# A change to a kernel

A Trainium2 kernel in Tile. Each change is traced through the code before it is run; then its result is given, and at the end why.

## The inputs

From the reference program:

~~~python
kernel_name = 'mk_conv_attn_hybrid_d4_conv_nhwc128_c1eae9'
~~~

The reference program's inputs, by name, type and shape:

~~~text
x: float32 [2, 64, 64, 128]
L0_conv_W_in: float32 [512, 128]
L0_conv_conv_w: float32 [256, 1, 3, 3]
L0_conv_conv_b: float32 [256]
L0_conv_x_proj_w: float32 [4, 40, 256]
L0_conv_dt_proj_w: float32 [4, 256, 8]
L0_conv_dt_proj_b: float32 [4, 256]
L0_conv_A_logs: float32 [1024, 16]
L0_conv_Ds: float32 [1024]
L0_conv_ln_w: float32 [256]
L0_conv_ln_b: float32 [256]
L0_conv_W_out: float32 [128, 256]
L1_conv_kernel: float32 [3, 3, 128, 128]
L1_conv_bias: float32 [128]
L1_conv_offset_w: float32 [3, 3, 128, 18]
L1_conv_offset_b: float32 [18]
L2_attn_W_in: float32 [128, 512]
L2_attn_W_delta: float32 [256, 256]
L2_attn_W_B: float32 [256, 256]
L2_attn_W_C: float32 [256, 256]
L2_attn_W_out: float32 [256, 128]
L2_attn_A: float32 [256, 256]
L2_attn_D: float32 [256]
L2_ffn_sigma: float32 [16]
L2_ffn_phi: float32 [4096, 16]
L2_ffn_M_u: float32 [4, 3, 128, 128]
L2_ffn_M_phi_plus: float32 [4, 16, 128, 128]
L2_ffn_M_phi_minus: float32 [4, 16, 128, 128]
L2_ffn_log_weights: float32 [4]
L2_ffn_gumbel: float32 [4]
L3_attn_Wq: float32 [128, 128]
L3_attn_bq: float32 [128]
L3_attn_Wk: float32 [128, 128]
L3_attn_bk: float32 [128]
L3_attn_Wv: float32 [128, 128]
L3_attn_bv: float32 [128]
L3_ffn_gate_w: float32 [64, 128]
L3_ffn_gate_b: float32 [64]
L3_ffn_weight1: float32 [64, 129, 512]
L3_ffn_weight2: float32 [64, 513, 128]
~~~

## The kernel

This version passes the check below. Parts that the changes do not touch are left out, as marked.

~~~python
from contextlib import ExitStack
import numpy as np
import concourse.bass as bass
import concourse.tile as tile
from concourse import mybir
from concourse.masks import make_identity
F32 = mybir.dt.float32
I32 = mybir.dt.int32
BF16 = mybir.dt.bfloat16
AF = mybir.ActivationFunctionType
ALU = mybir.AluOpType
AX = mybir.AxisListType
PSUM = bass.MemoryType.PSUM
DRAM = bass.MemoryType.DRAM
P = 128
B, HH, WW, C = 2, 64, 64, 128
# ... lines 17 to 19 left out
N = 512
PV = dict(conv_w=(0, 18), conv_b=(18, 2), dt_b=(20, 8), a_log=(28, 128), ds=(156, 8), ln_w=(164, 2), ln_b=(166, 2), bq=(168, 1), gate_b=(169, 1))
NPV = 170
RV = dict(offset_b=(0, 18), bias1=(18, 128), bkv=(146, 256), log_w=(402, 4), gumbel=(406, 4), sigma=(410, 16))
NRV = 426
PAD = 512
NPHI = PAD + L // 2
TS = 67
class Ctx:
# ... lines 29 to 40 left out
    def v(self, name):
        at, n = PV[name]
        return self.pv[:, at : at + n]
    def r(self, name):
        at, n = RV[name]
        return self.rv[:, at : at + n]
    def copy(self, out, in_):
        self.turn ^= 1
        if self.turn:
            self.nc.vector.tensor_copy(out, in_)
        else:
            self.nc.scalar.copy(out, in_)
def rsqrt(nc, pool, out, var, eps, shape, tag):
    v = pool.tile(shape, F32, name=f"{tag}_v", tag=f"{tag}_v")
    s = pool.tile(shape, F32, name=f"{tag}_s", tag=f"{tag}_s")
    nc.vector.tensor_scalar(v, var, eps, None, ALU.add)
# ... lines 57 to 60 left out
    nc.vector.tensor_scalar(s, s, -0.5, 1.5, ALU.mult, ALU.add)
    nc.vector.tensor_tensor(out, out, s, ALU.mult)
def to_channels(k, ps, out, tile_of, n):
    for g in range(0, n, 4):
# ... lines 65 to 67 left out
        k.copy(out[:, g * P : (g + 4) * P], pt)
def layernorm(k, pool, ps, t0, n, tag, xn=None, xt=None):
# ... lines 70 to 77 left out
    def normalised(i):
        if xn is not None:
# ... lines 80 to 84 left out
    if xt is None:
# ... lines 86 to 89 left out
def groupnorm(k, pool, ps, gmat, xt, tag):
# ... lines 91 to 103 left out
    nc.vector.tensor_tensor(q, q, mv[:, 1:2], ALU.add)
# ... lines 105 to 114 left out
def layer0(k):
    tc, nc, ins, X = k.tc, k.nc, k.ins, k.X
    T = N
    NC = L // T
    with ExitStack() as es:
        enter = es.enter_context
        cst = enter(tc.tile_pool(name="l0c", bufs=1))
        big = enter(tc.tile_pool(name="l0b", bufs=1))
        dr = enter(tc.tile_pool(name="l0d", bufs=1, space=DRAM))
# ... lines 124 to 129 left out
        for a in (0, 32, 64):
            nc.vector.tensor_copy(sel[a : a + 16], k.ident[a : a + 16, a : a + 16].unsqueeze(2).to_broadcast([16, 16, P]))
# ... lines 132 to 136 left out
        nc.scalar.activation(an.rearrange("p a n -> p (a n)"), k.v("a_log"), AF.Exp)
        nc.vector.tensor_scalar(an, an, -1.0, None, ALU.mult)
        dd = cst.tile([P, 8, P], F32, name="dd")
        for i in range(8):
            nc.vector.tensor_scalar(dd[:, i, :], k.ident, k.v("ds")[:, i : i + 1], None, ALU.mult)
# ... lines 142 to 144 left out
        for b in range(B):
            Xb = X[:, b * NTB : (b + 1) * NTB, :]
            with ExitStack() as e2:
                pre = e2.enter_context(tc.tile_pool(name=f"l0p{b}", bufs=1))
                wk = e2.enter_context(tc.tile_pool(name=f"l0w{b}", bufs=3))
                ps = e2.enter_context(tc.tile_pool(name=f"l0ps{b}", bufs=6, space=PSUM))
# ... lines 151 to 167 left out
                for h in range(2):
                    xp = pre.tile([P, 66, 66], F32, name="xp", bufs=2)
                    zero_frame(nc, xp)
                    for q in range(8):
                        px = ps.tile([P, N], F32, name="px", tag="ps")
                        nc.tensor.matmul(px, w_in[:, h * P : (h + 1) * P], xt[:, q * N : (q + 1) * N], start=True, stop=True)
                        k.copy(xp[:, 1 + 8 * q : 9 + 8 * q, 1:65], px.rearrange("p (h w) -> p h w", w=WW))
                    for q in range(8):
                        pc = ps.tile([P, N], F32, name="pc", tag="ps")
                        for t in range(9):
                            ky, kx = divmod(t, 3)
                            nc.tensor.matmul(pc, dw[:, h * 9 + t, :], xp[:, 8 * q + ky : 8 * q + ky + 8, kx : kx + WW], start=t == 0, stop=t == 8)
                        nc.scalar.activation(U[:, h, q * N : (q + 1) * N], pc, AF.Silu, bias=k.v("conv_b")[:, h : h + 1])
            with ExitStack() as e2:
                ch = e2.enter_context(tc.tile_pool(name=f"l0h{b}", bufs=2))
                sm = e2.enter_context(tc.tile_pool(name=f"l0s{b}", bufs=1))
                wk = e2.enter_context(tc.tile_pool(name=f"l0k{b}", bufs=3))
                bcp = e2.enter_context(tc.tile_pool(name=f"l0e{b}", bufs=2, space=DRAM))
                ps = e2.enter_context(tc.tile_pool(name=f"l0ys{b}", bufs=1, space=PSUM))
                pc_ = e2.enter_context(tc.tile_pool(name=f"l0yc{b}", bufs=1, space=PSUM))
                pa = e2.enter_context(tc.tile_pool(name=f"l0ya{b}", bufs=4, space=PSUM))
                py = e2.enter_context(tc.tile_pool(name=f"l0yp{b}", bufs=1, space=PSUM))
                stt = sm.tile([P, 16, 2], F32, name="stt")
                def prologue(kk, c, got):
                    uc = ch.tile([P, 2, T], F32, name="uc")
                    for h in range(2):
                        if kk % 2:
                            src = U[:, h, :].rearrange("p (g i w j) -> p w g j i", g=4, i=16, w=4)[:, c // 2, 2 * (c % 2) : 2 * (c % 2) + 2]
                            for g in range(2):
                                nc.scalar.copy(uc[:, h, g * 256 : (g + 1) * 256].rearrange("p (j i) -> p j i", j=16), src[:, g])
                        else:
                            src = U[:, h, (c // 2) * 1024 : (c // 2 + 1) * 1024].rearrange("p (i w j) -> p w i j", i=16, w=4)
                            for g in range(2):
                                nc.scalar.copy(uc[:, h, g * 256 : (g + 1) * 256].rearrange("p (i j) -> p i j", i=16), src[:, 2 * (c % 2) + g])
# ... lines 202 to 207 left out
                    nc.scalar.copy(xd, px)
# ... lines 209 to 211 left out
                    nc.scalar.copy(cs, xd[:80])
# ... lines 213 to 227 left out
                    nc.scalar.copy(cs[32:64], r[32:64])
                    nc.scalar.copy(cs[64:80], r[64:80])
                    nc.scalar.activation(e, e, AF.Exp, scale=-1.0)
# ... lines 231 to 234 left out
                    nc.gpsimd.tensor_tensor(dt, dt, e, ALU.add)
                    nc.scalar.copy(cs[64:80], r[64:80])
                    nc.scalar.activation(e, u, AF.Ln)
                    yield
                    nc.gpsimd.tensor_scalar(u, u, -1.0, None, ALU.add)
# ... lines 240 to 242 left out
                    nc.gpsimd.tensor_tensor(dt, dt, e, ALU.add)
                    yield
                    nc.gpsimd.tensor_tensor(du, dt, uc, ALU.mult)
                    got.append((uc, bc, cs, dt, du))
                todo = [(kk, ci) for kk in (0, 2, 1, 3) for ci in range(NC)]
                at = lambda i: (todo[i][0], NC - 1 - todo[i][1] if todo[i][0] >= 2 else todo[i][1])
                ready = []
                for _ in prologue(*at(0), ready):
# ... lines 251 to 259 left out
                def add_up(kk, c, yp):
                    for h in range(2):
                        if kk % 2:
                            o = Y[:, h, :].rearrange("p (i w) -> p w i", w=WW)[:, 8 * c : 8 * (c + 1), :]
                            nc.vector.tensor_tensor(o, yp[:, h, :].rearrange("p (w i) -> p w i", w=8), o, ALU.add)
                        else:
                            o = Y[:, h, c * T : (c + 1) * T]
                            if kk == 0:
                                nc.scalar.copy(o, yp[:, h, :])
                            else:
                                nc.vector.tensor_tensor(o, yp[:, h, :], o, ALU.add)
                with tc.manual_schedule():
                    rows, pcn, last, save = spread(ready[0][1], 0), c_row(ready[0][2], 0), None, None
                    for it, (kk, ci) in enumerate(todo):
                        c = at(it)[1]
                        uc, bc, cs, dt, du = ready.pop()
                        steps = prologue(*at(it + 1), ready) if it + 1 < len(todo) else iter(())
                        s_ = slice(None, None, -1) if kk >= 2 else slice(None)
                        for n in range(16):
                            if n % 4 == 0:
                                br = rows
                            S = wk.tile([P, 2, T], F32, name="S", bufs=4)
                            nc.gpsimd.tensor_tensor(S, du, br[:, n % 4, :].unsqueeze(1).to_broadcast([P, 2, T]), ALU.mult)
                            for h in range(2):
                                dA = pa.tile([P, T], F32, name="dA")
                                nc.scalar.activation(dA, dt[:, h, :], AF.Exp, scale=an[:, kk * 2 + h, n : n + 1])
                                init = 0.0 if ci == 0 else stt[:, n, h : h + 1]
                                nc.vector.tensor_tensor_scan(S[:, h, s_], dA[:, s_], S[:, h, s_], init, ALU.mult, ALU.add)
                            if save is not None:
                                nc.scalar.copy(*save)
                                save = None
                            if ci < NC - 1:
                                save = stt[:, n, :], (S[:, :, 0] if kk >= 2 else S[:, :, T - 1])
                            if n == 0:
                                if last is not None:
# ... lines 295 to 300 left out
                            nc.vector.tensor_tensor(M, S, pcn.unsqueeze(1).to_broadcast([P, 2, T]), ALU.mult)
                            next(steps, None)
                            if n == 14:
                                for _ in steps:
# ... lines 305 to 307 left out
                            elif ready:
                                pcn = c_row(ready[0][2], 0)
                            if n % 4 == 2:
                                if n < 14:
                                    rows = spread(bc, n // 4 + 1)
                                elif ready:
                                    rows = spread(ready[0][1], 0)
# ... lines 315 to 317 left out
            with ExitStack() as e2:
                wk = e2.enter_context(tc.tile_pool(name=f"l0f{b}", bufs=2))
                ps = e2.enter_context(tc.tile_pool(name=f"l0fs{b}", bufs=6, space=PSUM))
                for q in range(8):
                    s = slice(q * N, (q + 1) * N)
# ... lines 323 to 336 left out
                    for h in range(2):
                        o = Y[:, h, s]
                        nc.vector.scalar_tensor_tensor(o, o, k.v("ln_w")[:, h : h + 1], rs, ALU.mult, ALU.mult)
                        nc.vector.scalar_tensor_tensor(o, o, k.v("ln_b")[:, h : h + 1], zt[:, h, :], ALU.add, ALU.mult)
# ... lines 341 to 345 left out
                    nc.vector.tensor_tensor(o, po.rearrange("p (a c) -> p a c", c=C), o, ALU.add)
def zero_table(k, pool, table):
    nc = k.nc
    row = B * TS * 4
    z = pool.tile([P, row], F32, name="zero")
    nc.gpsimd.memset(z, 0.0)
    flat = table.rearrange("a c -> (a c)").rearrange("(p g f) -> p g f", p=P, f=row)
    nc.gpsimd.dma_start(out=flat, in_=z.unsqueeze(1).to_broadcast([P, TS, row]))
def layer1(k, table):
    tc, nc, ins, X = k.tc, k.nc, k.ins, k.X
    with ExitStack() as es:
        enter = es.enter_context
        cst = enter(tc.tile_pool(name="l1c", bufs=1))
# ... lines 359 to 362 left out
        with ExitStack() as e2:
            pre = e2.enter_context(tc.tile_pool(name="l1p", bufs=1))
            ps = e2.enter_context(tc.tile_pool(name="l1ps", bufs=6, space=PSUM))
# ... lines 366 to 372 left out
            for b in range(B):
# ... lines 374 to 380 left out
                for g in range(0, NTB, 4):
# ... lines 382 to 384 left out
                    k.copy(xk[:, g : g + 4, :].rearrange("p a c -> p (a c)"), pt)
                cells = table[b * TS * TS : (b + 1) * TS * TS, :].rearrange("(y x) c -> y x c", x=TS)
                for j in range(4):
                    dy, dx = divmod(j, 2)
# ... lines 389 to 393 left out
                for q in range(8):
                    po = ps.tile([P, N], F32, name="po1", tag="ps")
                    for t in range(9):
                        ky, kx = divmod(t, 3)
                        nc.tensor.matmul(po[:18, :], w_o[:, t, :], xp[:, 8 * q + ky : 8 * q + ky + 8, kx : kx + WW], start=t == 0, stop=t == 8)
                    k.copy(ot[:, q * N : (q + 1) * N], po[:18, :])
                for g in range(0, NTB, 16):
# ... lines 401 to 403 left out
                    nc.vector.tensor_tensor(
                        off[:, b * NTB + g : b * NTB + g + 16, :],
                        pt[:, : 16 * 18].rearrange("p (a o) -> p a o", o=18),
                        k.r("offset_b").unsqueeze(1).to_broadcast([P, 16, 18]),
                        ALU.add,
# ... lines 409 to 416 left out
            for a in range(2):
                nc.vector.tensor_tensor(pt, base[:, a], offs[:, a], ALU.add)
# ... lines 419 to 423 left out
                nc.vector.tensor_scalar(rest[:, a], frac[:, a], -1.0, 1.0, ALU.mult, ALU.add)
                nc.vector.tensor_scalar(cell[:, a], tf, -2.0, 64.0, ALU.max, ALU.min)
            for b in range(B):
                s = slice(b * NTB, (b + 1) * NTB)
                nc.vector.tensor_scalar(cell[:, 0, s], cell[:, 0, s], float(TS), float((b * TS + 2) * TS + 2), ALU.mult, ALU.add)
            nc.vector.tensor_tensor(tf, cell[:, 0], cell[:, 1], ALU.add)
# ... lines 430 to 434 left out
        with ExitStack() as e2:
            gp = e2.enter_context(tc.tile_pool(name="l1g", bufs=3))
            wk = e2.enter_context(tc.tile_pool(name="l1w", bufs=2))
            ps = e2.enter_context(tc.tile_pool(name="l1gs", bufs=6, space=PSUM))
            po_ = e2.enter_context(tc.tile_pool(name="l1go", bufs=2, space=PSUM))
            for t in range(NT):
# ... lines 441 to 449 left out
                nc.vector.tensor_tensor(
                    V,
                    G.rearrange("p o (q c) -> p (o q) c", c=C),
                    wt[:, t * 9 : (t + 1) * 9, :].rearrange("p o q -> p (o q)").unsqueeze(2).to_broadcast([P, 36, C]),
# ... lines 454 to 456 left out
                for g, n in ((0, 4), (4, 4), (8, 1)):
# ... lines 458 to 461 left out
                    nc.scalar.copy(vt[:, g * P : (g + n) * P], pv[:, : n * P])
# ... lines 463 to 466 left out
                nc.vector.tensor_tensor(X[:, t, :], po, X[:, t, :], ALU.add)
def norm_tokens(k, rs, sh):
    tc, nc, X = k.tc, k.nc, k.X
    with tc.tile_pool(name="l2n", bufs=1) as pre:
# ... lines 471 to 478 left out
def mixing_weights(k, dr, es):
# ... lines 480 to 482 left out
    cst = es.enter_context(tc.tile_pool(name="f2c", bufs=1))
    wp = es.enter_context(tc.tile_pool(name="f2w", bufs=2))
    def work():
# ... lines 486 to 490 left out
        nc.vector.tensor_tensor(y4, k.r("log_w"), k.r("gumbel"), ALU.add)
        nc.vector.tensor_reduce(one[:, 0:1], y4, AX.X, ALU.max)
        nc.vector.tensor_scalar(y4, y4, one[:, 0:1], None, ALU.subtract)
        nc.scalar.activation(y4, y4, AF.Exp)
        nc.vector.tensor_reduce(one[:, 0:1], y4, AX.X, ALU.add)
        nc.vector.reciprocal(one[:, 1:2], one[:, 0:1])
        nc.vector.tensor_scalar(y4, y4, one[:, 1:2], None, ALU.mult)
        nc.vector.tensor_reduce(one[:, 0:1], y4, AX.X, ALU.max)
        nc.vector.tensor_scalar(h4, y4, one[:, 0:1], None, ALU.is_equal)
        nc.vector.tensor_copy(t4[:, 0:1], h4[:, 0:1])
        for i in range(1, 4):
            nc.vector.tensor_tensor(t4[:, i : i + 1], t4[:, i - 1 : i], h4[:, i : i + 1], ALU.max)
        for i in range(3, 0, -1):
            nc.vector.tensor_tensor(h4[:, i : i + 1], t4[:, i : i + 1], t4[:, i - 1 : i], ALU.subtract)
        nc.vector.tensor_tensor(w4, h4, y4, ALU.subtract)
        nc.vector.tensor_tensor(w4, w4, y4, ALU.add)
        sg = cst.tile([P, 16], F32, name="sg")
        rt = cst.tile([P, 16], F32, name="rt")
        iv = cst.tile([P, 16], F32, name="iv")
        src = k.r("sigma")
        for i in range(2):
            nc.scalar.activation(rt, src, AF.Sqrt)
            nc.vector.tensor_scalar(iv, rt, 1e-30, None, ALU.max)
            nc.vector.reciprocal(iv, iv)
            nc.vector.tensor_tensor(iv, iv, src, ALU.mult)
            nc.vector.tensor_tensor(iv, iv, rt, ALU.add)
            nc.vector.tensor_scalar(sg, iv, 0.5, None, ALU.mult)
            src = sg
        def segments(out, m):
            nc.vector.tensor_scalar(out[:, 3], m[:, 0], w4[:, 0:1], None, ALU.mult)
            for i in range(1, 4):
                nc.vector.scalar_tensor_tensor(out[:, 3 - i], m[:, i], w4[:, i : i + 1], out[:, 4 - i], ALU.mult, ALU.add)
        mu = cst.tile([P, 4, 3 * C], F32, name="mu")
        nc.sync.dma_start(out=mu.rearrange("d i (t e) -> d i t e", e=C), in_=ins["mu2"].rearrange("i t d e -> d i t e"))
        mus = cst.tile([P, 4, 3 * C], F32, name="mus")
        segments(mus, mu)
        nc.sync.dma_start(out=mdr.rearrange("g d e -> d g e"), in_=mus)
        for f in range(16):
            m = wp.tile([P, 4, 2, C], F32, name="m")
            nc.sync.dma_start(out=m[:, :, 0, :], in_=ins["mpp2"][:, f].rearrange("i d e -> d i e"))
            nc.sync.dma_start(out=m[:, :, 1, :], in_=ins["mpm2"][:, f].rearrange("i d e -> d i e"))
            s = wp.tile([P, 4, 2, C], F32, name="smf")
            segments(s, m)
            nc.vector.tensor_scalar(s, s, sg[:, f : f + 1], None, ALU.mult)
            w = wp.tile([P, 4, 2, C], F32, name="wf")
            nc.vector.tensor_tensor(w[:, :, 0], s[:, :, 0], s[:, :, 1], ALU.add)
            nc.vector.tensor_tensor(w[:, :, 1], s[:, :, 0], s[:, :, 1], ALU.subtract)
            nc.sync.dma_start(out=wdr[:, f].rearrange("g d e -> d g e"), in_=w.rearrange("d g l e -> d g (l e)"))
        return wdr, mdr
    return work
def layer2(k, x1, x3, rs, sh, wdr, mdr):
    tc, nc, ins = k.tc, k.nc, k.ins
    T = N
    NB = T // P
    NCH = L // T
    DG = 8
    NG = 256 // DG
    R = 4
    HKW = 2 * (13 * P + DW)
    with ExitStack() as es:
        enter = es.enter_context
        cst = enter(tc.tile_pool(name="l2c", bufs=1))
        gc = enter(tc.tile_pool(name="l2g", bufs=2))
# ... lines 554 to 564 stand in the diff
        nc.sync.dma_start(out=w_in, in_=ins["w_in2"])
        a_t = cst.tile([P, 2, 256], F32, name="a_t")
        w_o = cst.tile([P, 2, C], F32, name="w_o2")
# ... lines 568 to 578 stand in the diff
        ur = cst.tile([P, 2, 16, C], F32, name="ur")
        hk = cst.tile([P, HKW], F32, name="hk")
        halo = cst.tile([P, 2], F32, name="halo")
        def chunk(x, b, c):
            t0 = b * L + c * T
            return x[t0 : t0 + T, :].rearrange("(i p) c -> p i c", p=P)
        def prologue(b, c, got):
            xi = sm.tile([P, NB, C], F32, name="xi", tag="s2")
            nc.sync.dma_start(out=xi, in_=chunk(x1, b, c))
            yield
            yield
            pt = ps.tile([P, N], F32, name="pt", tag="ps")
            for j in range(NB):
                i = b * NTB + c * NB + j
                o = sm.tile([P, C], F32, name="xn", bufs=2)
                nc.scalar.activation(o, xi[:, j, :], AF.Identity, bias=sh[:, i : i + 1], scale=rs[:, i : i + 1])
                nc.tensor.transpose(pt[:, j * P : (j + 1) * P], o, k.ident)
                yield
            xt = sm.tile([P, T], F32, name="xt2", tag="s2")
            nc.scalar.copy(xt, pt)
            xtd = ddr.tile([P, T], F32, name="xtd")
            nc.sync.dma_start(out=xtd, in_=xt)
            yield
            xs = sm.tile([P, 2, N], F32, name="xs", tag="s4")
            for h in range(2):
                px = ps.tile([P, N], F32, name="px2", tag="ps")
                nc.tensor.matmul(px, w_in[:, h * P : (h + 1) * P], xt, start=True, stop=True)
                yield
                nc.scalar.copy(xs[:, h, :], px)
            ea = cst.tile([P, 2, 256], F32, name="ea")
            g = gc.tile([P, 2, T], F32, name="g")
            cv = gc.tile([P, 2, T], F32, name="cv")
            drow = ddr.tile([256, T], F32, name="drow")
            for w_, what in (("w_delta2", 0), ("w_b2", 1), ("w_c2", 2)):
                w = cst.tile([P, 2, 256], F32, name="w")
                nc.sync.dma_start(out=w, in_=ins[w_].rearrange("(a p) c -> p a c", p=P))
                yield
                yield
                if what == 0:
                    pd = ps.tile([P, N], F32, name="pd0", tag="ps")
                    for i in range(2):
                        nc.tensor.matmul(pd[:, :256], xs[:, i, 0:1].to_broadcast([P, P]), w[:, i, :], start=i == 0, stop=i == 1)
                    yield
                    nc.vector.tensor_tensor(ea, a_t, pd[:, :256].unsqueeze(1).to_broadcast([P, 2, 256]), ALU.mult)
                    yield
                    nc.scalar.activation(ea, ea, AF.Exp)
                for h in range(2):
                    pw = ps.tile([P, N], F32, name="pw2", tag="ps")
                    for i in range(2):
                        nc.tensor.matmul(pw, w[:, i, h * P : (h + 1) * P], xs[:, i, :], start=i == 0, stop=i == 1)
                    yield
                    if what == 0:
                        d = sm.tile([P, N], F32, name="d", tag="s2")
                        nc.scalar.copy(d, pw)
                        nc.sync.dma_start(out=drow[h * P : (h + 1) * P, :], in_=d)
                    elif what == 1:
                        nc.vector.tensor_tensor(g[:, h, :], pw, xs[:, h, :], ALU.mult)
                    else:
                        nc.scalar.copy(cv[:, h, :], pw)
            got.append((xtd, g, cv, drow, ea))
        def epilogue(b, c, xtd, zd):
            y = sm.tile([P, NG * NB, DG], F32, name="y2", tag="s4")
            for j in range(4):
                src = bass.AP(zd.tensor, zd.offset + 32 * j * 32 * DG, [[33 * DG, 32], [P * 32 * DG, NG * NB], [1, DG]])
                nc.sync.dma_start(out=y[32 * j : 32 * j + 32], in_=src)
            yv = y.rearrange("p (a q) e -> p q a e", q=NB)
            for q2 in range(0, NB, 2):
                xt = sm.tile([P, 2 * P], F32, name="xt3", tag="s2")
                nc.sync.dma_start(out=xt, in_=xtd[:, q2 * P : (q2 + 2) * P])
                yield
                yield
                pg = ps.tile([P, 2, 256], F32, name="pg", tag="ps")
                for q in range(2):
                    nc.tensor.matmul(pg[:, q, :], xt[:, q * P : (q + 1) * P], w_in[:, 256:512], start=True, stop=True)
                yield
                zt = sm.tile([P, 2, 256], F32, name="zt2", tag="s2")
                nc.scalar.activation(zt, pg, AF.Tanh, scale=0.5)
                yield
                nc.vector.scalar_tensor_tensor(zt, zt, 1.0, pg, ALU.add, ALU.mult)
                yield
                ze = zt.rearrange("p q (a e) -> p q a e", e=DG)
                nc.gpsimd.tensor_tensor(ze, yv[:, q2 : q2 + 2], ze, ALU.mult)
                yield
                yield
                pt = ps.tile([P, N], F32, name="pty", tag="ps")
                for q in range(2):
                    for h in range(2):
                        nc.tensor.transpose(pt[:, (2 * q + h) * P : (2 * q + h + 1) * P], zt[:, q, h * P : (h + 1) * P], k.ident)
                yield
                yt = sm.tile([P, 2, 2, P], F32, name="yt2", tag="s2")
                nc.scalar.copy(yt.rearrange("p q h t -> p (q h t)"), pt)
                yield
                po = ps.tile([P, N], F32, name="po3", tag="ps")
                for q in range(2):
                    for h in range(2):
                        nc.tensor.matmul(po[:, q * P : (q + 1) * P], yt[:, q, h, :], w_o[:, h, :], start=h == 0, stop=h == 1)
                o = sm.tile([P, 2, C], F32, name="xo", tag="s2")
                nc.sync.dma_start(out=o, in_=chunk(x1, b, c)[:, q2 : q2 + 2, :])
                yield
                yield
                yield
                nc.vector.scalar_tensor_tensor(o, po[:, : 2 * P].rearrange("p (a c) -> p a c", c=C), 0.5, o, ALU.mult, ALU.add)
                nc.sync.dma_start(out=chunk(x2, b, c)[:, q2 : q2 + 2, :], in_=o)
        def inputs(b, c, box):
            xu = sm.tile([P, NB, C], F32, name="xu", tag="s2b")
# ... lines 684 to 686 left out
            st = sm.tile([P, NB, 6], F32, name="stf")
            mv = sm.tile([P, NB, 2], F32, name="mvf")
            v = sm.tile([P, NB, 4], F32, name="vf")
            for i in range(NB):
                nc.vector.bn_stats(st[:, i, :], xu[:, i, :])
            for i in range(NB):
# ... lines 693 to 695 left out
            nc.gpsimd.tensor_scalar(va, mv[:, :, 1], 1e-5, None, ALU.add)
# ... lines 697 to 702 left out
            nc.gpsimd.tensor_scalar(t, t, -0.5, 1.5, ALU.mult, ALU.add)
# ... lines 704 to 708 left out
            for i in range(NB):
                if i % 2:
                    yield
                nc.scalar.activation(xu[:, i, :], xu[:, i, :], AF.Identity, bias=v[:, i, 3:4], scale=v[:, i, 1:2])
            yield
            pt = ps.tile([P, N], F32, name="ptf", tag="ps")
            for i in range(NB):
                nc.tensor.transpose(pt[:, i * P : (i + 1) * P], xu[:, i, :], k.ident)
            yield
            xc = sm.tile([P, 2 + T], F32, name="xc")
            if c == 0:
                nc.gpsimd.memset(xc[:, 0:2], 0.0)
            else:
                nc.scalar.copy(xc[:, 0:2], halo)
            nc.scalar.copy(xc[:, 2:], pt)
            nc.scalar.copy(halo, xc[:, T:])
            yield
            pr = ps.tile([P, 2, 2, C], F32, name="pr", tag="ps")
            for a in range(2):
                for i in range(NB):
                    nc.tensor.matmul(pr[64 - 64 * (i % 2) : 128 - 64 * (i % 2), a, i // 2, :], perm[:, a, :], xu[:, i, :], start=True, stop=True)
            yield
            nc.scalar.copy(ur[:, :, 2 * c : 2 * c + 2, :], pr)
            box["xc"] = xc
            yield
        def convolve(b, c, lo, hi, box):
            t0 = c * 256
            np_ = min(hi, 2 * c) - lo
            near = hi == 2 * c + 2
            seg = {0: 0, 1: 1, 2: 2, 3: 2}.get(c, 3)
            todo = [(f, o) for f in range(16) for o in range(2)]
            wh = (np_ - 1) * P + DW
            slots = min(4, HKW // wh)
            ds, ms = {}, {}
            def hslot(i):
                return hk[:, i % slots * wh : (i % slots + 1) * wh]
            def load_h(i):
                if np_ > 0 and i < len(todo):
                    row = ins["phi2"][todo[i][0], todo[i][1], 0:1]
                    at = t0 - (lo + np_ - 1) * P + PAD - P
                    nc.sync.dma_start(out=hslot(i), in_=bass.AP(row.tensor, row.offset + at, [[1, P], [1, wh]]))
            def load_d(i):
                if near and i < len(todo):
                    f, o = todo[i]
                    t = fp.tile([P, DW], F32, name="hd")
                    row = ins["phi2"][f, o, 0:1]
                    nc.sync.dma_start(out=t, in_=bass.AP(row.tensor, row.offset + PAD - P, [[1, P], [1, DW]]))
                    ds[i] = t
            def load_m(f):
                if f < 16:
                    ms[f] = fp.tile([P, 2, C], F32, name="mw", bufs=2)
                    nc.sync.dma_start(out=ms[f], in_=wdr[seg, f].rearrange("d (l e) -> d l e", e=C))
            load_m(0)
            for i in range(slots - 1):
                load_h(i)
            for i in range(2):
                load_d(i)
            yield
            yield
            yield
            if "acc" not in box:
# ... lines 770 to 808 stand in the diff
        def finish(b, c, box):
            acc, xc = box["acc"], box["xc"]
            mw = sm.tile([P, 3 * C], F32, name="mw3", tag="s2b")
            nc.sync.dma_start(out=mw, in_=mdr[{0: 0, 1: 1, 2: 2, 3: 2}.get(c, 3)])
            yield
            yield
            for a in range(2):
                for i in range(3):
                    nc.tensor.matmul(acc[:, a, :], mw[:, i * C : (i + 1) * C], xc[:, 2 + a - i : 2 + a - i + 511 : 2], start=False, stop=a == 1 and i == 2)
            yield
            o = sm.tile([P, T], F32, name="of", tag="s2b")
            nc.scalar.copy(o.rearrange("p (s a) -> p a s", a=2), acc)
            yield
            pt = ps.tile([P, N], F32, name="pto", tag="ps")
            for i in range(NB):
                nc.tensor.transpose(pt[:, i * P : (i + 1) * P], o[:, i * P : (i + 1) * P], k.ident)
            yield
            xo = sm.tile([P, NB, C], F32, name="xf", tag="s2b")
            nc.sync.dma_start(out=xo, in_=chunk(x2, b, c))
            yield
            yield
            yield
            nc.vector.tensor_tensor(xo, pt.rearrange("p (a c) -> p a c", c=C), xo, ALU.add)
            nc.sync.dma_start(out=chunk(x3, b, c), in_=xo)
            yield
        todo = [(b, c) for b in range(B) for c in range(NCH)]
        boxes = {i: {} for i in todo}
        rows, Ss, ready, side, back = {}, {}, {}, [], []
        def step(q):
            while q:
                if next(q[0], q) is not q:
                    return
                q.pop(0)
        def advance(q):
            q[:] = [gen for gen in q if next(gen, q) is not q]
        def load_row(r):
            i, r = divmod(r, 256 // R)
            if i < len(todo):
                row = rp.tile([P, R, T], F32, name="row")
                nc.sync.dma_start(out=row, in_=ready[i][3][r * R : (r + 1) * R, :].partition_broadcast(P))
                rows[i, r] = row
# ... lines 850 to 878 stand in the diff
                pass
            ready[0] = got.pop()
# ... lines 881 to 923 stand in the diff
                            if b_ == 1 and c_ + 1 < NCH:
                                back.append(convolve(b_, c_ + 1, 0, 2 * c_ + 2, boxes[b_, c_ + 1]))
                        if got:
                            ready[i + 1] = got.pop()
                        if not side or (back and back[0].gi_code is convolve.__code__):
                            step(back)
                    if c < NCH - 1:
                        save = state[:, :, gi * DG : (gi + 1) * DG], S[:, :, :, T - 1]
                    zq.append(contract(i, gi, zd))
                zd_ = zd
            while zq:
                advance(zq)
            last = todo[-1]
            for gen in (epilogue(*last, ready[len(todo) - 1][0], zd_), *back, inputs(*last, boxes[last]), convolve(*last, 2 * NCH - 2, 2 * NCH, boxes[last]), finish(*last, boxes[last])):
                for _ in gen:
                    pass
def layer3a(k):
    tc, nc, ins, X = k.tc, k.nc, k.ins, k.X
    with ExitStack() as es:
        enter = es.enter_context
        cst = enter(tc.tile_pool(name="a3c", bufs=1))
        pool = enter(tc.tile_pool(name="a3p", bufs=2))
        wk = enter(tc.tile_pool(name="a3w", bufs=4))
        ps = enter(tc.tile_pool(name="a3ps", bufs=6, space=PSUM))
        pk = enter(tc.tile_pool(name="a3pk", bufs=2, space=PSUM))
        wq = cst.tile([P, C], F32, name="wq")
        nc.sync.dma_start(out=wq, in_=ins["wq3"])
        wkv = cst.tile([P, 2, C], F32, name="wkv")
        nc.sync.dma_start(out=wkv[:, 0, :], in_=ins["wk3"])
        nc.sync.dma_start(out=wkv[:, 1, :], in_=ins["wv3"])
        for b in range(B):
            xt = pool.tile([P, L], F32, name="xt3")
            layernorm(k, pool, ps, b * NTB, NTB, "ln3", xt=xt)
            qt = pool.tile([P, L], F32, name="qt")
            for q in range(8):
                s = slice(q * N, (q + 1) * N)
                pq = ps.tile([P, N], F32, name="pq3", tag="ps")
                nc.tensor.matmul(pq, wq, xt[:, s], start=True, stop=True)
                nc.scalar.activation(qt[:, s], pq, AF.Exp, bias=k.v("bq"))
            kvp = pk.tile([P, C], F32, name="kvp")
            for i in range(NTB):
                pkv = ps.tile([P, 2, C], F32, name="pkv", tag="ps")
                flat = pkv.rearrange("p a c -> p (a c)")
                nc.tensor.matmul(flat, xt[:, i * P : (i + 1) * P], wkv.rearrange("p a c -> p (a c)"), start=True, stop=False)
                nc.tensor.matmul(flat, k.ones, k.r("bkv")[0:1, :], start=False, stop=True)
                kv = wk.tile([P, 2, C], F32, name="kv")
                nc.scalar.activation(kv[:, 0, :], pkv[:, 0, :], AF.Exp)
                nc.vector.tensor_copy(kv[:, 1, :], pkv[:, 1, :])
                nc.tensor.matmul(kvp, kv[:, 0, :], kv[:, 1, :], start=i == 0, stop=i == NTB - 1)
            kvs = pool.tile([P, C], F32, name="kvs")
            nc.vector.tensor_copy(kvs, kvp)
            for g in range(0, NTB, 4):
                po = ps.tile([P, N], F32, name="po4", tag="ps")
                for j in range(4):
                    nc.tensor.matmul(po[:, j * P : (j + 1) * P], qt[:, (g + j) * P : (g + j + 1) * P], kvs, start=True, stop=True)
                o = X[:, b * NTB + g : b * NTB + g + 4, :]
                nc.vector.tensor_tensor(o, po.rearrange("p (a c) -> p a c", c=C), o, ALU.add)
def layer3f(k, out):
    tc, nc, ins, X = k.tc, k.nc, k.ins, k.X
    NE, EG, HF = 64, 8, 512
    with ExitStack() as es:
        enter = es.enter_context
        cst = enter(tc.tile_pool(name="m3c", bufs=1))
        ps = enter(tc.tile_pool(name="m3ps", bufs=5, space=PSUM))
        pa = enter(tc.tile_pool(name="m3pa", bufs=1, space=PSUM))
# ... lines 989 to 994 left out
        wp1 = enter(tc.tile_pool(name="m3w1", bufs=2))
        with ExitStack() as e2:
# ... lines 997 to 1003 left out
            for b in range(B):
                xt = pre.tile([P, L], F32, name=f"xt4_{b}")
                layernorm(k, pre, ps, b * NTB, NTB, "ln4", xn=xn[:, b * NTB : (b + 1) * NTB, :], xt=xt)
                xts.append(xt)
            lg = pre.tile([P, L], F32, name="lg")
            for q in range(8):
                s = slice(q * N, (q + 1) * N)
# ... lines 1011 to 1021 left out
            nc.scalar.activation(lg, lg, AF.Exp, bias=sm[:, 0:1], accum_out=sm[:, 1:2])
# ... lines 1023 to 1026 left out
            pp = pa.tile([P, P], F32, name="pp")
# ... lines 1028 to 1031 left out
        wp2 = enter(tc.tile_pool(name="m3w2", bufs=4))
        pooled = xw.rearrange("p (b e) -> p e b", b=B)
        hid = cst.tile([P, NE, 4, B], F32, name="hid")
        phid = pa.tile([P, NE, 4, B], F32, name="phid")
# ... lines 1036 to 1041 left out
        nc.vector.tensor_tensor(hid, phid, b1.unsqueeze(3).to_broadcast([P, NE, 4, B]), ALU.add)
        nc.scalar.activation(hid, hid, AF.Gelu)
        pout = pa.tile([P, B, NE], F32, name="pout")
# ... lines 1045 to 1052 left out
        nc.vector.tensor_tensor(oc, pout, b2.unsqueeze(1).to_broadcast([P, B, NE]), ALU.add)
# ... lines 1054 to 1060 left out
        for b in range(B):
            for g in range(0, NTB, 4):
# ... lines 1063 to 1065 left out
                s = slice(b * NTB + g, b * NTB + g + 4)
                nc.vector.tensor_tensor(X[:, s, :], py.rearrange("p (a c) -> p a c", c=C), X[:, s, :], ALU.add)
# ... lines 1068 to 1074 left out
def kernel_body(tc, ins, out, stages=STAGES):
    nc = tc.nc
    with ExitStack() as es:
        pool = es.enter_context(tc.tile_pool(name="top", bufs=1))
        dr = es.enter_context(tc.tile_pool(name="topd", bufs=1, space=DRAM))
# ... lines 1080 to 1085 left out
        if two or "0" in stages or "1" in stages:
            with tc.tile_pool(name="x01", bufs=1) as xp:
                k.X = xp.tile([P, NT, C], F32, name="X")
                move(nc, k.X, tokens(x))
                if "1" in stages:
                    table = dr.tile([B * TS * TS, 4 * C], F32, name="table")
                    with tc.tile_pool(name="zt", bufs=1) as zp:
                        zero_table(k, zp, table)
# ... lines 1094 to 1110 left out
        with tc.tile_pool(name="x3", bufs=1) as xp:
# ... lines 1112 to 1119 left out
def laid_out(i):
# ... lines 1121 to 1124 left out
    pv = {
# ... lines 1126 to 1129 left out
        "ds": cols(i["L0_conv_Ds"]),
# ... lines 1131 to 1143 left out
    assert all(pv[n].shape[1] == w for n, (_, w) in PV.items())
# ... lines 1145 to 1147 left out
    rows = np.asarray(i["L0_conv_x_proj_w"]).transpose(2, 0, 1)
    for at in (0, 32, 64):
        xp[:, :, at : at + 16] = rows[:, :, 24:40]
    xp[:, :, 96:104] = rows[:, :, 0:8]
    xp[:, :, 112:128] = rows[:, :, 8:24]
# ... lines 1153 to 1190 left out
def kernel(**inputs):
# ... lines 1192 to 1195 left out
    for name, a in laid_out(inputs).items():
        arrays[f"in_{name}_dram"] = a
        ins[name] = nc.dram_tensor(f"in_{name}_dram", a.shape, mybir.dt.from_np(a.dtype), kind="ExternalInput").ap()
# ... lines 1199 to 1203 left out
~~~

## The check

Each version is built for the chip and then run in the instruction-level simulator with its race detector on. The run must end, and the outputs must be finite and agree with the reference within bounds. A version can fail by a data race, a semaphore race, a deadlock, NaN or inf, wrong values, a read of memory that it has not written, or a refusal by the build. The simulator fills memory that was never written with NaN and refuses most reads of bytes that still belong to an earlier tile. Tile gives a tile its slot at its first write; tiles of one tag take their slots in the order in which the code first writes them, while other ready work may be reordered; a deadlock over slots is found when the kernel is built.

## Change 1, to the kernel above

~~~diff
--- before.py
+++ after.py
@@ -554,11 +554,13 @@
         sm = enter(tc.tile_pool(name="l2s", bufs=1))
         rp = enter(tc.tile_pool(name="l2r", bufs=3))
         sp = enter(tc.tile_pool(name="l2h", bufs=3))
-        zp = enter(tc.tile_pool(name="l2z", bufs=3))
+        zp = enter(tc.tile_pool(name="l2z", bufs=2))
         fp = enter(tc.tile_pool(name="l2f", bufs=3))
         ddr = enter(tc.tile_pool(name="l2d", bufs=2, space=DRAM))
-        pa = enter(tc.tile_pool(name="l2pa", bufs=1, space=PSUM))
+        pa = enter(tc.tile_pool(name="l2pa", bufs=3, space=PSUM))
+        pz_ = enter(tc.tile_pool(name="l2pz", bufs=1, space=PSUM))
         ps = enter(tc.tile_pool(name="l2ps", bufs=1, space=PSUM))
+        pf = enter(tc.tile_pool(name="l2pf", bufs=2, space=PSUM))
         pc = enter(tc.tile_pool(name="l2pc", bufs=1, space=PSUM))
         x2 = enter(tc.tile_pool(name="l2x", bufs=1, space=DRAM)).tile([B * L, C], F32, name="x2")
         w_in = cst.tile([P, 512], F32, name="w_in2")
@@ -568,11 +570,6 @@
         for dst, src in ((a_t, "a2"), (w_o, "w_out2")):
             nc.sync.dma_start(out=dst, in_=ins[src].rearrange("(a p) c -> p a c", p=P))
         state = cst.tile([P, 2, 256], F32, name="state")
-        Zs = pa.tile([P, 2, DG, 32], F32, name="Z")
-        pes = pa.tile([P, 2, 256], F32, name="pef")
-        dAs = [pa.tile([P, 2, T], F32, name=f"dA{i}") for i in range(2)]
-        for t in dAs:
-            nc.vector.memset(t[:, :, 0:1], 0.0)
         perm = cst.tile([P, 2, 64], F32, name="perm")
         for a in range(2):
             nc.vector.tensor_copy(perm[:, a, :], k.ident[:, a::2][:, ::-1])
@@ -770,39 +767,41 @@
                 box["acc"] = pc.tile([P, 2, 256], F32, name="acc")
                 box["first"] = True
             acc = box["acc"]
-            full, late = [], []
+            full, late, steps = [], [], [0]
             def behind():
-                for f, o, a, e in late:
-                    nc.tensor.matmul(acc[:, a, :], ms[f][:, o, :], e, start=box["first"], stop=False)
+                for f, o, e in late:
+                    nc.tensor.matmul(acc.rearrange("p a s -> p (a s)"), ms[f][:, o, :], e, start=box["first"], stop=False)
                     box["first"] = False
-                    if o == 1 and a == 1:
+                    if o == 1:
                         load_m(f + 2)
                 late.clear()
-                for f, o, a, pe in full:
-                    e = fp.tile([P, 256], F32, name="e")
-                    nc.scalar.copy(e, pe)
-                    late.append((f, o, a, e))
-                full.clear()
+                while full and steps[0] - full[0][0] >= 0:
+                    _, f, o, pe = full.pop(0)
+                    e = fp.tile([P, N], F32, name="e", bufs=2)
+                    nc.scalar.copy(e, pe.rearrange("p a s -> p (a s)"))
+                    late.append((f, o, e))
+                steps[0] += 1
             load_m(1)
             n4 = 0
             for ui, (f, o) in enumerate(todo):
                 load_d(ui + 2)
                 load_h(ui + slots - 1)
+                mm = []
                 for a in range(2):
-                    par, shift = (a, 0) if o == 0 else (1 - a, 1 - a)
-                    mm = [(hslot(ui), lo + j, (np_ - 1 - j) * P, 256) for j in range(np_)]
+                    par, at = (a, 1) if o == 0 else (1 - a, a)
+                    mm += [(a, par, hslot(ui), lo + j, (np_ - 1 - j) * P + at, 256) for j in range(np_)]
                     if near:
-                        mm += [(ds[ui], 2 * c, 0, 256), (ds[ui], 2 * c + 1, 0, 128)]
-                    pe = pes[:, a]
-                    for i, (h, j, at, n) in enumerate(mm):
-                        nc.tensor.matmul(pe[:, 256 - n :], ur[:, par, j, :], h[:, at + 1 - shift : at + 1 - shift + n], start=i == 0, stop=i + 1 == len(mm))
-                        n4 += 1
-                        if i + 1 == len(mm):
-                            full.append((f, o, a, pe))
-                        if n4 == 4 or (i + 1 == len(mm) and len(mm) < 4):
-                            n4 = 0
-                            yield
-                            behind()
+                        mm += [(a, par, ds[ui], 2 * c, at, 256), (a, par, ds[ui], 2 * c + 1, at, 128)]
+                pe = pf.tile([P, 2, 256], F32, name="pef")
+                for i, (a, par, h, j, at, n) in enumerate(mm):
+                    nc.tensor.matmul(pe[:, a, 256 - n :], ur[:, par, j, :], h[:, at : at + n], start=i == 0, stop=i + 1 == len(mm))
+                    n4 += 1
+                    if i + 1 == len(mm):
+                        full.append((steps[0], f, o, pe))
+                    if n4 == 4:
+                        n4 = 0
+                        yield
+                        behind()
             for _ in range(3):
                 yield
                 behind()
@@ -850,29 +849,37 @@
         def make_inputs(r):
             i, r = divmod(r, 256 // R)
             if i < len(todo):
-                gi, q = divmod(r * R, DG)
+                d = r * R
+                gi, q = divmod(d, DG)
                 if q == 0:
                     Ss[i, gi] = sp.tile([P, 2, DG, T], F32, name="S")
-                row, g = rows[i, r], ready[i][1]
-                nc.gpsimd.tensor_tensor(Ss[i, gi][:, :, q : q + R, :], row.unsqueeze(1).to_broadcast([P, 2, R, T]), g.unsqueeze(2).to_broadcast([P, 2, R, T]), ALU.mult)
+                S = Ss[i, gi][:, :, q : q + R, :]
+                row, g, ea = rows[i, r], ready[i][1], ready[i][4]
+                nc.gpsimd.tensor_tensor(S, row.unsqueeze(1).to_broadcast([P, 2, R, T]), g.unsqueeze(2).to_broadcast([P, 2, R, T]), ALU.mult)
+                if todo[i][1] > 0:
+                    if d in (0, 2 * DG):
+                        m = slice(0, 256 - 2 * DG) if d == 0 else slice(256 - 2 * DG, 256)
+                        nc.gpsimd.tensor_tensor(state[:, :, m], state[:, :, m], ea[:, :, m], ALU.mult)
+                    nc.gpsimd.tensor_tensor(S[:, :, :, 0], S[:, :, :, 0], state[:, :, d : d + R], ALU.add)
         def contract(i, gi, zd):
             S, cv = Ss.pop((i, gi)), ready[i][2]
-            for q in range(NB):
-                yield
-                if q > 0:
-                    evict_z(gi, q - 1, Z, zd)
-                yield
-                Z = Zs[:, q % 2]
-                for h in range(2):
-                    for j in range(4):
-                        s = slice(q * P + 32 * j, q * P + 32 * j + 32)
-                        nc.tensor.matmul(Z[32 * j : 32 * j + 32], cv[:, h, s], S[:, h, :, s], start=h == 0, stop=h == 1)
-            yield
-            evict_z(gi, NB - 1, Z, zd)
-        def evict_z(gi, q, Z, zd):
-            ze = zp.tile([P, 32, DG], F32, name="ze")
-            nc.scalar.copy(ze.rearrange("p t e -> p e t"), Z)
-            nc.sync.dma_start(out=zd[gi, q], in_=ze.rearrange("p t e -> p (t e)"))
+            for _ in range(2):
+                yield
+            for q2 in range(0, NB, 2):
+                Z = pz_.tile([P, 2, DG, 32], F32, name="Z")
+                for q in range(2):
+                    for h in range(2):
+                        for j in range(4):
+                            s = slice((q2 + q) * P + 32 * j, (q2 + q) * P + 32 * j + 32)
+                            nc.tensor.matmul(Z[32 * j : 32 * j + 32, q], cv[:, h, s], S[:, h, :, s], start=h == 0, stop=h == 1)
+                    yield
+                for _ in range(1):
+                    yield
+                ze = zp.tile([P, 2, 32, DG], F32, name="ze")
+                nc.scalar.copy(ze.rearrange("p q t e -> p q e t"), Z)
+                nc.sync.dma_start(out=zd[gi, q2 : q2 + 2].rearrange("q p t e -> p q (t e)"), in_=ze.rearrange("p q t e -> p q (t e)"))
+                if q2 == 0:
+                    yield
         with tc.manual_schedule():
             got = []
             for _ in prologue(*todo[0], got):
@@ -881,43 +888,39 @@
             for r in range(2):
                 load_row(r)
             make_inputs(0)
-            zq, save, nda = [], None, 0
+            zq, save, want = [], None, []
             for i, (b, c) in enumerate(todo):
                 _, g, cv, drow, ea = ready[i]
                 zd = ddr.tile([NG, NB, P, 32, DG], F32, name="zd")
                 if i + 1 < len(todo):
                     pro = prologue(*todo[i + 1], got)
                 for gi in range(NG):
-                    S = Ss[i, gi]
                     for j in range(DG):
                         d = gi * DG + j
                         r = i * (256 // R) + d // R
                         if d % R == 0:
                             load_row(r + 2)
                             make_inputs(r + 1)
-                            if c > 0:
-                                if d in (0, 2 * DG):
-                                    m = slice(0, 256 - 2 * DG) if d == 0 else slice(256 - 2 * DG, 256)
-                                    nc.vector.tensor_tensor(state[:, :, m], state[:, :, m], ea[:, :, m], ALU.mult)
-                                nc.vector.tensor_tensor(S[:, :, j : j + R, 0], S[:, :, j : j + R, 0], state[:, :, d : d + R], ALU.add)
-                        h, d2, j2 = j % 2, d - j % 2, j - j % 2
-                        dA = dAs[nda % 2]
-                        nda += 1
-                        for e in range(2):
-                            nc.scalar.activation(dA[:, e, 1:], rows[i, d2 // R][:, (d2 + e) % R, 1:], AF.Exp, scale=a_t[:, h, d2 + e : d2 + e + 1])
-                        s = S[:, h, j2 : j2 + 2, :].rearrange("p e t -> p (e t)")
-                        nc.vector.tensor_tensor_scan(s, dA.rearrange("p e t -> p (e t)"), s, 0.0, ALU.mult, ALU.add)
+                        S = Ss[i, gi]
+                        row = rows[i, d // R]
+                        for h in range(2):
+                            dA = pa.tile([P, T], F32, name="dA2")
+                            nc.scalar.activation(dA, row[:, j % R, :], AF.Exp, scale=a_t[:, h, d : d + 1])
+                            s = S[:, h, j, :]
+                            nc.vector.tensor_tensor_scan(s, dA, s, 0.0, ALU.mult, ALU.add)
                         if j == 2 and save is not None:
                             nc.scalar.copy(*save)
                             save = None
                         advance(zq)
-                        if gi == 1 and j == 3 and i > 0:
-                            side.append(epilogue(*todo[i - 1], ready.pop(i - 1)[0], zd_))
+                        if gi == 1 and j == 4 and i > 0:
+                            want.append(epilogue(*todo[i - 1], ready.pop(i - 1)[0], zd_))
                         if gi == 12 and j == 0 and i + 1 < len(todo):
-                            side.append(pro)
+                            want.append(pro)
+                        if want and not (back and back[0].gi_code is not convolve.__code__):
+                            side.append(want.pop(0))
                         busy = bool(side)
                         step(side)
-                        if busy and not side and gi < 12:
+                        if busy and not side and gi < 12 and not want:
                             b_, c_ = todo[i - 1]
                             box = boxes[b_, c_]
                             back += [inputs(b_, c_, box), convolve(b_, c_, 0 if b_ == 0 else 2 * c_, 2 * c_ + 2, box), finish(b_, c_, box)]
~~~

### Trace

1. Hunks, in order.
- Pools: `zp` 3 to 2 slots, `pa` 1 to 3, new PSUM pools `pz_` (1) and `pf` (2).
- Removed: `Zs`, `pes`, `dAs` and the memset of column 0.
- `convolve`: `pe` becomes a `pf` tile holding both halves, `e` becomes [P, 512] with `bufs=2`, and the accumulation into `acc` is one 512-column matmul. The tap offsets are rewritten.
- `make_inputs`: the fold of `state` into `S` moves here, onto gpsimd, one row group ahead.
- `contract`: Z tiles of two q, one `ze` per pair, one DMA per pair.
- Main loop: one scan per (d, h) with init 0.0, a `dA2` tile, and a `want` queue before `side`.

2. Do the PSUM banks fit? Before: Z 1, pes 1, two dA of [P,2,512] F32 at 2 each, ps 1, pc 1, so 8. After: `dA2` is [P,512], 1 bank times 3; Z is 2*8*32*4 = 2048 B, 1; ps 1; `pef` 1 times 2; acc 1. The sum is 8, which fits exactly.

3. SBUF growth. `ze` goes from 3 x 1 KiB to 2 x 2 KiB, and `e` from 3 x 1 KiB to 2 x 2 KiB. That is 2 KiB more. `DW` and several tiles are left out, so no total can be formed; a small risk stays.

4. Are the tap offsets the same? Old: `at + 1 - shift`. For o=0 shift is 0, giving +1; new `at`=1. For o=1 shift=1-a, giving +a; new `at`=a. `par` is unchanged. The widest read ends at (np_-1)*P+257, as before. The values match.

5. `pe` has only one `start=i == 0` for two halves. With np_=0 and near, `mm` is a=0: 256 columns, then the last 128; a=1: the same. Matmul 0 clears the bank's bits and writes a=0. Matmul 2 has no start and lands on a=1, whose bits are clear, so it overwrites all 256; matmul 3 adds to the last 128. The Trainium skill's PSUM page states that first_mm clears the whole bank and that later writes overwrite where the bit is clear. With np_>0, each half's first tap is also 256 wide. Correct sums.

6. Does each `pe` get evicted at a safe time? `yield` now happens only at `n4 == 4`. The lengths of `mm`: b=0 gives 2(2c+2)=4(c+1); b=1 near gives 4; the far call has np_=2c_+2 and gives 4(c_+1). All are multiples of 4, so the last matmul always meets a yield, and `behind()` then copies `pe`. `steps[0] - full[0][0] >= 0` always holds. Next `behind` issues the `acc` matmul, before another `e` is made. The three trailing `behind` calls flush the last `e`. Two slots of `pef` and two of `e` suffice.

7. `load_m(f + 2)` runs after the o=1 matmul of f. That matmul is the last reader of `ms[f]`, so the two-slot tag rotates in order. `acc`: the first 512-wide matmul starts it; `finish` adds with start=False on set bits. The flattened order (a s) matches `pe`.

8. Scan. Old pairs used dA column 0 = 0 as a reset. New init 0.0 gives dA[0]*0 + S[0] = S[0]. Could dA[0] be inf? It is the exp of the same kind of product as every other column, and for c>0 it equals `ea`, already used; nothing singles it out. j%R equals d%R as DG=8, R=4. One operand is in PSUM, the other in SBUF, which VectorE permits. Every (d,h) is scanned once.

9. Fold timing, the most delicate change. At chunk i-1, d=252, `make_inputs` for chunk i, d=0 multiplies state[0:240] and adds state[0:4]. Saves are made at j==2 of the next gi: gi=29's at d=242, gi=30's at d=250. So 0:240 is complete. The gi=31 save is made at chunk i, d=2; columns 240:256 are scaled when group d=16 is made, at d=12, after it. Middle: group d=8 is made at d=4, while the save that replaces state[8:16] comes at d=18. Last: group 252 is read at d=248, and its overwrite comes in the next chunk. No stale or double-scaled column appears.

10. Does `ea` survive? It has one slot in `cst`; chunk i's last use is at d=12, while prologue i+1 is released from gi 12. For the use at d=252, `ready[i+1]` must exist: the prologue has 23 yields, so from d=96 it ends near d=120 plus any delay. For c==0, state is not read, so unwritten state is never touched. gpsimd operands are all in SBUF, and each Q7 core reads its own partitions; Tile orders gpsimd against the scalar save and the vector scan.

11. `contract`: two leading yields; advance 3 and 4 issue q=0,1; 6 evicts; 7 and 8 issue q=2,3; 10 evicts. Advances 1 to 8 fall in gi+1, 9 and 10 at gi+2 j=0,1. The next contract's Z is first written on its advance 3, gi+2 j=2. One Z slot is enough. S: gi is read until gi+1 j=7; gi+2 is first written at gi+1 j=4, gi+3 at gi+2 j=4. Three slots hold.

12. Z flags: for q=1, h=0 clears bits in each quadrant, q=0 columns included, but q=0 is finished, and bits not data are cleared. h=1 accumulates only on its own q. Four column quadrants are written by separate 32-row outputs. The `ze` copy has shapes [P,2,8,32] both sides, three free dims. The DMA sides are both [P,2,256], covering the same bytes in zd as two old writes.

13. Does the epilogue read zd after the last eviction? Contract 31 of chunk i-1 ends at gi=1 j=1 of chunk i; the epilogue is created at j=4 or later. `ready[i-1]` was read by contract at gi=0, before the pop.

14. Could `want` starve or drop work? It waits only while back[0] is `inputs` or `finish`; with `side` empty, `step(back)` runs these every d, roughly 10 to 20 steps. The epilogue has 24 yields, so it ends about d=37 to 65, below gi 12 (d=96). `want` is then empty, so `back` is extended. The prologue ends well before `load_row` needs it at d=248. While a side generator runs, back moves only in convolve, or by the first segment of `finish`, which has no ps tile. The single ps slot is not held across both.

15. Leftovers: no printed line still names `nda`, `dAs`, `pes` or `Zs`. Rows: r, r+1, r+2 live, three slots.

16. Weighing. No fault was found on the traced lines. The riskiest new access is the early gpsimd scaling of `state`; it is closed by `m = slice(0, 256 - 2 * DG)` together with the save at `j == 2`. The remaining doubt is SBUF space and unseen lines. The forecast is a pass.

Verdict before the run: it passes the check (chance of passing: 88 in 100).

### Result

The version passed the check.

## Why change 1 passed

A near version deadlocked:

~~~text
DeadlockException: Deadlock detected!
Tile pt_31676 (needed by I-31679, InstMatmult from kernel.py::592) is waiting for a slot of tag 'ps' of pool 'l2ps' (bufs=1); all of that tag's slots are held by pto_31594.
Tile xn_31708 (needed by I-31709, InstActivation from kernel.py::591) is waiting for a slot of tag 'xn' (without tag= or offset=, a tile's tag is its name) of pool 'l2s' (bufs=2); all of that tag's slots are held by xn_31677, xn_31694.
If the tiles on a line above must be live at the same time, raise bufs= for their tag or give some of them another tag.
  line 1201, in kernel: with tile.TileContext(nc) as tc:
~~~

From that version to this one:

~~~diff
--- before.py
+++ after.py
@@ -889,5 +889,5 @@
                 load_row(r)
             make_inputs(0)
-            zq, save = [], None
+            zq, save, want = [], None, []
             for i, (b, c) in enumerate(todo):
                 _, g, cv, drow, ea = ready[i]
@@ -914,10 +914,12 @@
                         advance(zq)
                         if gi == 1 and j == 4 and i > 0:
-                            side.append(epilogue(*todo[i - 1], ready.pop(i - 1)[0], zd_))
+                            want.append(epilogue(*todo[i - 1], ready.pop(i - 1)[0], zd_))
                         if gi == 12 and j == 0 and i + 1 < len(todo):
-                            side.append(pro)
+                            want.append(pro)
+                        if want and not (back and back[0].gi_code is not convolve.__code__):
+                            side.append(want.pop(0))
                         busy = bool(side)
                         step(side)
-                        if busy and not side and gi < 12:
+                        if busy and not side and gi < 12 and not want:
                             b_, c_ = todo[i - 1]
                             box = boxes[b_, c_]
~~~

The place most likely to break is the single PSUM slot of tag `ps` in pool `l2ps`, shared by `prologue`, `epilogue`, `inputs` and `finish`.

`finish` fills `pto` and passes four yields before its `nc.vector.tensor_tensor(xo, pt.rearrange(...), xo, ALU.add)` reads it. While `side` is non-empty, `back` is stepped only if its head is `convolve`.

In the near version `side.append(pro)` ran at gi 12 whatever `back` held. The message fits a `finish` frozen between filling and reading `pto`: the prologue's `pt` needs a slot "held by pto_31594", whose reader is emitted only after `side` empties. `xn` is the knock-on effect. Its two slots feed transposes into the blocked `pt`, so the third waits.

Here `if want and not (back and back[0].gi_code is not convolve.__code__)` admits a side generator only when `back` is empty or headed by `convolve`, which allocates from `pf`, not `ps`. If `convolve` ends meanwhile, `step` runs `finish` only to its first yield, before `pto`. The added `and not want` keeps new back work from being queued while a generator waits.

The deciding rule comes from the message and the code: with `bufs=1` and the order pinned by `tc.manual_schedule()`, a holder's last reader must be emitted before the next tile's first write wherever it would otherwise be held up behind that write. Tile found this deadlock while building, so the near version had no program for a chip.

The trace in hindsight. The forecast was right. Step 14 decided it: it saw that `want` waits while back[0] is `inputs` or `finish`, and that `back` moves alongside `side` only in `convolve` or "by the first segment of `finish`, which has no ps tile". It did not quote the gates that make this true. The recounts agree: 23 yields in the prologue, 24 in the epilogue, 8 PSUM banks, and evictions at advances 6 and 10. Step 3's space doubt rested on left-out lines such as `DW`; the build settles it. Step 14's "roughly 10 to 20 steps" was an estimate, since part of `inputs` is left out. The final drain, where `epilogue` runs before the remaining `back`, went unexamined; the pass settles it for these sizes.

To carry over. When generators that share a one-slot tag are interleaved by hand, check at each point where one can be frozen whether it holds the slot with its reader still unemitted. Then find the line that keeps the other from starting there.
